# A change to a kernel

A Trainium2 kernel in Tile for eight cores. Each change is traced through the code before it is run; then its result is given, and at the end why.

## The inputs

From the reference program:

~~~python
kernel_name = 'mk_sandwich_d1_jaxref_r8_a65bbf'
~~~

The reference program's inputs, by name, type and shape, before any split over the cores:

~~~text
L0_attn_x: bfloat16 [4, 512, 256]
L0_attn_Wq: bfloat16 [256, 256]
L0_attn_Wk: bfloat16 [256, 256]
L0_attn_Wv: bfloat16 [256, 256]
L0_attn_Wo: bfloat16 [256, 256]
L0_ffn_gate_w: bfloat16 [16, 256]
L0_ffn_expert_gate_up: bfloat16 [16, 352, 256]
L0_ffn_expert_down: bfloat16 [16, 256, 176]
L0_ffn_shared_gate_up: bfloat16 [1408, 256]
L0_ffn_shared_down: bfloat16 [256, 704]
L0_ffn_shared_gate_vec: bfloat16 [1, 256]
~~~

## The kernel

This version passes the check below.

~~~python
import numpy as np
from concourse import mybir
import concourse.bass as bass
F16 = mybir.dt.float16
BF = mybir.dt.bfloat16
F32 = mybir.dt.float32
I32 = mybir.dt.int32
ACT = mybir.ActivationFunctionType
ALU = mybir.AluOpType
EPS = 1e-5
G8 = [list(range(8))]
NT = 28
def input_shard_spec():
    return {
        "L0_attn_x": (("core_a", "core_b"), None, None),
        "L0_ffn_expert_gate_up": (("core_a", "core_b", "hbm"), None, None),
        "L0_ffn_expert_down": (("core_a", "core_b", "hbm"), None, None),
    }
def _constants():
    ident = np.eye(128, dtype=np.float32)
    perm = np.zeros((128, 256), np.float32)
    for hd in range(8):
        for d in range(16):
            perm[16 * hd + d, 32 * hd + d] = 1.0
            if d % 2 == 0:
                perm[16 * hd + d + 1, 32 * hd + 16 + d] = -1.0
            else:
                perm[16 * hd + d - 1, 32 * hd + 16 + d] = 1.0
    r = np.arange(128)
    fold = ((r[:, None] // 32 == r[None, :] // 32) & (r[:, None] % 16 == r[None, :] % 16)).astype(np.float32)
    p88 = np.zeros((128, 88), np.float32)
    for e in range(2):
        for gu in range(2):
            for t in range(22):
                p88[44 * e + 22 * gu + t, 44 * (t // 11) + 22 * e + 11 * gu + t % 11] = 1.0
    c1 = np.concatenate([perm, ident], 1)
    c2 = np.concatenate([fold, p88], 1)
    inv = 10000.0 ** (-np.arange(0, 16, 2, dtype=np.float32) / 16.0)
    ang = np.arange(512, dtype=np.float32)[:, None] * inv[None, :].astype(np.float32)
    cos, sin = np.cos(ang), np.sin(ang)
    tab = np.zeros((128, 512), np.float32)
    for p in range(128):
        d = p % 32
        tab[p] = cos[:, d // 2] if d < 16 else sin[:, (d - 16) // 2]
    by_half = []
    for h in range(2):
        m = (np.arange(128)[:, None] <= 2 * np.arange(64)[None, :] + h).astype(np.float32)
        by_half.append(np.concatenate([tab[:, h::2], m], 1))
    f = np.float16
    return c1.astype(f), c2.astype(f), tab.astype(f), np.stack(by_half).astype(f)
def kernel(tc, ins, outs):
    nc = tc.nc
    ET = mybir.EngineType
    with tc.manual_schedule(engines={ET.PE, ET.Activation, ET.DVE}):
        _body(tc, nc, ins, outs)
def _body(tc, nc, ins, outs):
    c1_np, c2_np, tab_np, hq_np = _constants()
    c1_d = nc.inline_tensor(c1_np, name="c1")
    c2_d = nc.inline_tensor(c2_np, name="c2")
    tab_d = nc.inline_tensor(tab_np, name="rope")
    hq_d = nc.inline_tensor(hq_np, name="rope_half")
    x_d = ins["L0_attn_x"]
    out_d = outs[0]
    with tc.sbuf_pool(name="sb", bufs=1) as sb, tc.sbuf_pool(name="wk", bufs=3) as wk, \
            tc.psum_pool(name="ps", bufs=1) as ps:
        def big(name):
            return ps.tile([128, 2, 512], F32, name=name, tag="big", bufs=3)
        def one(name, tag="one"):
            return ps.tile([128, 512], F32, name=name, tag=tag, bufs=1)
        nc.scalar.preload_act_table_set("natural_log_exp_and_others")
        xt = [sb.tile([128, 2, 256], BF, name="xt%d" % t) for t in range(2)]
        c1 = sb.tile([128, 384], F16, name="c1")
        c2 = sb.tile([128, 216], F16, name="c2")
        tab = sb.tile([128, 512], F16, name="tab")
        wn = {nm: sb.tile([128, 2, 256], BF, name="w" + nm) for nm in ("k", "q", "v", "o")}
        def load_x(t):
            nc.sync.dma_start(out=xt[t][:], in_=x_d[0, 256 * t:256 * t + 256, :].rearrange("(j p) d -> p j d", p=128))
        def load_w(nm, eng):
            eng.dma_start(out=wn[nm][:], in_=ins["L0_attn_W" + nm].rearrange("(b p) i -> p b i", p=128))
        load_x(0)
        nc.scalar.dma_start(out=c1[:], in_=c1_d[:, :])
        load_x(1)
        load_w("q", nc.scalar)
        load_w("k", nc.scalar)
        nc.scalar.dma_start(out=tab[:], in_=tab_d[:, :])
        load_w("v", nc.scalar)
        warm = sb.tile([128, 512], BF, name="warm")
        nc.vector.memset(warm[:], 0.0)
        pid = nc.sync.partition_id()
        h = nc.sync.snap(pid % 2)
        hq = sb.tile([128, 320], F16, name="hq")
        nc.sync.dma_start(out=hq[:], in_=hq_d[bass.ds(h, 1)].rearrange("o p c -> (o p) c"))
        dve_h = nc.vector.snap(nc.vector.partition_id() % 2)
        VA = [sb.tile([128, 2, 16, 17], F16, name="VA%d" % t) for t in range(2)]
        eps = sb.tile([128, 1], F32, name="eps")
        nc.gpsimd.memset(eps[:], EPS)
        nc.gpsimd.dma_start(out=c2[:], in_=c2_d[:, :])
        for t in range(2):
            nc.gpsimd.memset(VA[t][:, :, :, 16:17], 1.0)
        gnat = sb.tile([88, 8, 256], BF, name="gnat")
        nc.sync.dma_start(out=gnat[:], in_=ins["L0_ffn_expert_gate_up"].rearrange("e (q j) h -> (e q) j h", j=8))
        snat = sb.tile([88, 2, 256], BF, name="snat")
        nc.sync.dma_start(out=snat[:], in_=ins["L0_ffn_shared_gate_up"].rearrange("(g c q) h -> c q g h", g=2, c=8)[bass.ds(pid, 1)].rearrange("o q g h -> (o q) g h"))
        dnat = sb.tile([128, 2, 2, 176], BF, name="dnat")
        for e in range(2):
            nc.gpsimd.dma_start(out=dnat[:, :, e, :], in_=ins["L0_ffn_expert_down"][e].rearrange("(hh p) i -> p hh i", p=128))
        sdnat = sb.tile([128, 2, 96], BF, name="sdnat")
        nc.gpsimd.memset(sdnat[:, :, 88:96], 0.0)
        nc.sync.dma_start(out=sdnat[:, :, 0:88], in_=ins["L0_ffn_shared_down"].rearrange("(hh p) (c q) -> c p hh q", p=128, c=8)[bass.ds(pid, 1)].rearrange("o p hh q -> (o p) hh q"))
        load_w("o", nc.sync)
        xq = sb.tile([128, 2, 256], BF, name="xq")
        nc.sync.dma_start(out=xq[:], in_=x_d[0].rearrange("(t p g) d -> g p t d", g=2, p=128)[bass.ds(h, 1)].rearrange("o p t d -> (o p) t d"))
        gw = sb.tile([17, 256], BF, name="gw")
        nc.sync.dma_start(out=gw[0:16, :], in_=ins["L0_ffn_gate_w"][:, :])
        nc.sync.dma_start(out=gw[16:17, :], in_=ins["L0_ffn_shared_gate_vec"][:, :])
        GS = sb.tile([128, 16, 4, 6], BF, name="GS")
        GA = [sb.tile([128, 16, 4, 11], BF, name="GA%d" % i) for i in range(2)]
        D = [sb.tile([128, 256], BF, name="D%d" % i) for i in range(4)]
        nc.gpsimd.memset(GS[:, 8:16, :, 5], 0.0)
        dre = sb.tile([128, 2, 22, 2, 8], BF, name="dre")
        perm = c1[:, 0:256]
        ident = c1[:, 256:384]
        fold = c2[:, 0:128]
        p88 = c2[0:88, 128:216]
        mask = hq[:, 256:320]
        def rsqrt_act(var, n, name):
            lv = wk.tile([128, n], F32, name="lv_" + name)
            nc.scalar.activation(out=lv[:], in_=var, func=ACT.Ln, bias=eps[:, 0:1])
            y = wk.tile([128, n], F32, name="rs_" + name)
            nc.scalar.activation(out=y[:], in_=lv[:], func=ACT.Exp, scale=-0.5)
            return y
        def rsqrt_dve(var, name):
            v = wk.tile([128, 1], F32, name="v_" + name)
            nc.vector.tensor_scalar(out=v[:], in0=var, scalar1=EPS, scalar2=256.0, op0=ALU.add, op1=ALU.mult)
            y = wk.tile([128, 1], F32, name="y_" + name)
            nc.vector.tensor_scalar(out=y[:].bitcast(I32), in0=v[:].bitcast(I32), scalar1=-0.5, scalar2=1597463007.0, op0=ALU.mult, op1=ALU.add)
            for c in (3.0, 12.0):
                a = wk.tile([128, 1], F32, name="a_" + name)
                nc.vector.scalar_tensor_tensor(out=a[:], in0=y[:], scalar=v[:, 0:1], in1=y[:], op0=ALU.mult, op1=ALU.mult)
                y2 = wk.tile([128, 1], F32, name="y2_" + name)
                nc.vector.scalar_tensor_tensor(out=y2[:], in0=a[:], scalar=c, in1=y[:], op0=ALU.subtract, op1=ALU.mult)
                y = y2
            return y
        def stats(src, mv, name):
            bs = wk.tile([128, 6], F32, name="bs_" + name)
            nc.vector.bn_stats(out=bs[:], in_=src)
            nc.vector.bn_aggr(out=mv, in_=bs[:])
        xn = [sb.tile([128, 2, 256], F16, name="xn%d" % t) for t in range(2)]
        xnT = [sb.tile([128, 2, 256], F16, name="xnT%d" % t) for t in range(2)]
        wT = {nm: sb.tile([128, 2, 512], BF, name="wT" + nm) for nm in ("k", "q")}
        wvT = sb.tile([128, 2, 256], BF, name="wvT")
        KT = [sb.tile([128, 4, 256], F16, name="KT%d" % t) for t in range(2)]
        QT = [sb.tile([128, 4, 128], F16, name="QT%d" % t) for t in range(2)]
        mv1 = [sb.tile([128, 2, 2], F32, name="mv1_%d" % t) for t in range(2)]
        rs1 = {}
        def ln1_stats(t):
            bss = []
            for j in range(2):
                bs = wk.tile([128, 6], F32, name="bs_x", tag="bs_x", bufs=4)
                nc.vector.bn_stats(out=bs[:], in_=xt[t][:, j, :])
                bss.append(bs)
            for j, bs in enumerate(bss):
                nc.vector.bn_aggr(out=mv1[t][:, j, :], in_=bs[:])
            rs1[t] = rsqrt_act(mv1[t][:, :, 1], 2, "x%d" % t)
        def ln1_apply(t):
            eng = nc.vector if t == 0 else nc.gpsimd
            for j in range(2):
                eng.tensor_scalar(out=xn[t][:, j, :], in0=xt[t][:, j, :], scalar1=mv1[t][:, j, 0:1], scalar2=rs1[t][:, j:j + 1],
                                        op0=ALU.subtract, op1=ALU.mult)
        def x_transpose(t):
            xp = one("xp")
            xpv = xp[:].bitcast(F16)[:, 0:512].rearrange("p (a b) -> p a b", a=2)
            for jj in range(2):
                for hh in range(2):
                    nc.tensor.transpose(xpv[:, hh, 128 * jj:128 * jj + 128], xn[t][:, jj, 128 * hh:128 * hh + 128], ident)
            nc.vector.tensor_copy(xnT[t][:], xpv)
        def w_prep(nm):
            wp = big("wp")
            for ih in range(2):
                for b in range(2):
                    nc.tensor.matmul(wp[:, ih, 256 * b:256 * b + 256], lhsT=wn[nm][:, b, 128 * ih:128 * ih + 128], rhs=perm, start=True, stop=True)
            nc.scalar.copy(wT[nm][:, 0, :], wp[:, 0, :])
            if nm == "q":
                nc.vector.tensor_copy(wT[nm][:, 1, :], wp[:, 1, :])
            else:
                nc.scalar.copy(wT[nm][:, 1, :], wp[:, 1, :])
        def wv_prep():
            wvp = one("wvp", "two")
            wvv = wvp[:].bitcast(F16)
            for b in range(2):
                for ih in range(2):
                    nc.tensor.transpose(wvv[:, 256 * ih + 128 * b:256 * ih + 128 * b + 128], wn["v"][:, b, 128 * ih:128 * ih + 128].bitcast(F16), ident)
            nc.scalar.copy(wvT[:], wvp[:].bitcast(BF)[:, 0:512].rearrange("p (a b) -> p a b", a=2))
        def q_proj(t):
            qp = big("qp")
            for g in range(4):
                for ih in range(2):
                    nc.tensor.matmul(qp[:, g // 2, 256 * (g % 2):256 * (g % 2) + 256], lhsT=wT["q"][:, ih, 128 * g:128 * g + 128],
                                     rhs=xnT[t][:, ih, :], start=(ih == 0), stop=(ih == 1))
            QA = wk.tile([128, 4, 128], F16, name="QA")
            src = qp[:].rearrange("p b (a c g) -> p g (b a) c", a=2, g=2)[:, bass.ds(dve_h, 1)].rearrange("p o a c -> p (o a) c")
            nc.vector.tensor_tensor(out=QA[:], in0=src, in1=hq[:, 128 * t:128 * t + 128].unsqueeze(1).to_broadcast([128, 4, 128]), op=ALU.mult)
            return QA
        def q_fold(t, QA):
            qs = one("qs", "two")
            nc.tensor.matmul(qs[:], lhsT=fold, rhs=QA[:].rearrange("p a b -> p (a b)"), start=True, stop=True)
            nc.scalar.mul(QT[t][:].rearrange("p a b -> p (a b)"), qs[:], 0.25)
        def k_proj(t):
            kp = big("kp")
            for g in range(4):
                for ih in range(2):
                    nc.tensor.matmul(kp[:, g // 2, 256 * (g % 2):256 * (g % 2) + 256], lhsT=wT["k"][:, ih, 128 * g:128 * g + 128],
                                     rhs=xnT[t][:, ih, :], start=(ih == 0), stop=(ih == 1))
            for g in (1, 3):
                nc.vector.tensor_tensor(out=KT[t][:, g - 1:g + 1, :], in0=kp[:, g // 2, :].rearrange("p (a c) -> p a c", a=2),
                                        in1=tab[:, 256 * t:256 * t + 256].unsqueeze(1).to_broadcast([128, 2, 256]), op=ALU.mult)
        def v_proj(t):
            vp = big("vp")[:, 0, :]
            for j in range(2):
                for ih in range(2):
                    nc.tensor.matmul(vp[:, 256 * j:256 * j + 256], lhsT=xnT[t][:, ih, 128 * j:128 * j + 128], rhs=wvT[:, ih, :], start=(ih == 0), stop=(ih == 1))
            nc.scalar.copy(VA[t][:, :, :, 0:16], vp.rearrange("p (j h d) -> p j h d", j=2, d=16))
        def prep_gate_up(hh):
            gp = big("gp")
            gv = gp[:].bitcast(F16)
            for j in range(8):
                nc.tensor.transpose(gv[:, 0, 88 * j:88 * j + 88], gnat[:, j, 128 * hh:128 * hh + 128].bitcast(F16), p88)
            for gu in range(2):
                nc.tensor.transpose(gv[:, 1, 88 * gu:88 * gu + 88], snat[:, gu, 128 * hh:128 * hh + 128].bitcast(F16), ident[0:88, 0:88])
            gb = gp[:].bitcast(BF)
            ssrc = gb[:, 1, 0:176].rearrange("p (g q) -> p g q", g=2)
            nc.vector.tensor_copy(GS[:, :, 2 * hh:2 * hh + 2, 0:5], ssrc[:, :, 0:80].rearrange("p g (m q) -> p q g m", m=5))
            nc.vector.tensor_copy(GS[:, 0:8, 2 * hh:2 * hh + 2, 5], ssrc[:, :, 80:88].rearrange("p g q -> p q g"))
            src = gb[:, 0, 0:704].rearrange("p (j r e c) -> p r e j c", j=8, r=2, e=2)
            for grp in range(2):
                dst = GA[grp][:, :, 2 * hh:2 * hh + 2, :].rearrange("p (e j) g t -> p e j (g t)", e=2)
                nc.vector.tensor_copy(dst, src[:, grp])
        def prep_down():
            for hh in range(2):
                nc.gpsimd.tensor_copy(dre[:, hh], dnat[:, hh].rearrange("p e (t j) -> p t e j", j=8))
            dp = big("dp")
            dv = dp[:].bitcast(F16)
            db = dp[:].bitcast(BF)
            for hh in range(2):
                nc.tensor.transpose(dv[0:96, 1, 128 * hh:128 * hh + 128], sdnat[:, hh, :].bitcast(F16), ident)
            for gr in range(3):
                n = (128, 128, 96)[gr]
                for hh in range(2):
                    src = dre[:, hh].rearrange("p t e j -> p (t e j)")[:, 128 * gr:128 * gr + n].bitcast(F16)
                    nc.tensor.transpose(dv[0:n, 0, 256 * gr + 128 * hh:256 * gr + 128 * hh + 128], src, ident)
            nc.vector.tensor_copy(D[3][0:96, :], db[0:96, 1, 0:256])
            for gr in range(3):
                n = (128, 128, 96)[gr]
                nc.vector.tensor_copy(D[gr][0:n, :], db[0:n, 0, 256 * gr:256 * gr + 256])
        GSall = sb.tile([128, 8 * 16, 4, 6], BF, name="GSall")
        GAall = [sb.tile([128, 8 * 16, 4, 11], BF, name="GAall%d" % i) for i in range(2)]
        DS = sb.tile([128, 6, 256], BF, name="DS")
        DA = sb.tile([128, 8, 256], BF, name="DA")
        DB = sb.tile([128, 8, 256], BF, name="DB")
        DC = sb.tile([128, 6, 256], BF, name="DC")
        def send_weights():
            gpat = "R p c -> S p R c"
            dpat = "R (t p) f -> S (R p) t f"
            def gop(dst, src):
                return (dst[:].rearrange("p (r q) a t -> p r (q a t)", r=8), src[:].rearrange("p q a t -> p (q a t)"), gpat, dst)
            sends = [gop(GSall, GS), (DS[:], D[3][0:96, :], dpat, DS), gop(GAall[0], GA[0]), (DA[:], D[0][:], dpat, DA),
                     gop(GAall[1], GA[1]), (DB[:], D[1][:], dpat, DB), (DC[:], D[2][0:96, :], dpat, DC)]
            with tc.collective(replica_groups=G8, shared_outs=[s[3][:] for s in sends], sems=7) as cc:
                incs = [cc.remote_dma_broadcast_einops(d, s, remote_sem=cc.sems[i], repeat=pat, sizes={"p": 16} if pat is dpat else None) for i, (d, s, pat, _) in enumerate(sends)]
                for i, s in enumerate(sends):
                    cc.wait_inc(cc.sems[i], incs[i], acquire=[s[3][:]])
        def w_gu(t, k, hh):
            if t >= 22:
                return GSall[:, :, 2 * hh + k, t - 22]
            return GAall[t // 11][:, :, 2 * hh + k, t % 11]
        def w_d(t):
            if t >= 22:
                return DS[:, t - 22, :]
            return (DA, DB, DC)[t // 8][:, t % 8, :]
        WoT = sb.tile([128, 2, 256], BF, name="WoT")
        gwT = sb.tile([128, 2, 17], BF, name="gwT")
        def wo_prep():
            op_ = one("op_", "two")
            ov = op_[:].bitcast(F16)
            for b in range(2):
                for hh in range(2):
                    nc.tensor.transpose(ov[:, 256 * hh + 128 * b:256 * hh + 128 * b + 128], wn["o"][:, b, 128 * hh:128 * hh + 128].bitcast(F16), ident)
            for hh in range(2):
                nc.tensor.transpose(ov[:, 512 + 32 * hh:512 + 32 * hh + 17], gw[:, 128 * hh:128 * hh + 128].bitcast(F16), ident[0:17, 0:17])
            ob_ = op_[:].bitcast(BF)
            nc.vector.tensor_copy(WoT[:], ob_[:, 0:512].rearrange("p (a b) -> p a b", a=2))
            nc.vector.tensor_copy(gwT[:], ob_[:, 512:576].rearrange("p (a b) -> p a b", a=2)[:, :, 0:17])
        NB = {0: (128, 64), 1: (128, 128, 128, 64)}
        W = {0: 192, 1: 448}
        def att_scores(t, g):
            res = []
            for pr in range(2):
                sx = big("sx")
                for kb in range(len(NB[t])):
                    n = NB[t][kb]
                    for i in range(2):
                        rows = slice(64 * pr + 32 * i, 64 * pr + 32 * i + 32)
                        nc.tensor.matmul(sx[:, i, 128 * kb:128 * kb + n], lhsT=KT[kb // 2][rows, g, 128 * (kb % 2):128 * (kb % 2) + 128], rhs=QT[t][rows, g, 128 - n:128],
                                         start=True, stop=True, tile_position=(64 * pr + 32 * i, 0))
                px = wk.tile([128, 2, W[t]], BF, name="px%d" % t, tag="px%d" % t, bufs=6)
                nc.scalar.activation(out=px[:], in_=sx[:, :, 0:W[t]], func=ACT.Exp)
                vx = px[:, :, W[t] - 192:W[t]].rearrange("p i (a c) -> p i a c", c=64)[:, :, 0:3:2, :]
                nc.vector.tensor_tensor(out=vx, in0=vx, in1=mask.unsqueeze(1).unsqueeze(1).to_broadcast([128, 2, 2, 64]), op=ALU.mult)
                res.append(px)
            return res
        def att_pv(t, g, pxs, po):
            nb = len(NB[t])
            for j in range(4):
                hd = 4 * g + j
                px, i = pxs[j // 2], j % 2
                for kb in range(nb):
                    n = NB[t][kb]
                    nc.tensor.matmul(po[128 - n:128, hd, 0:17], lhsT=px[:, i, 128 * kb:128 * kb + n], rhs=VA[kb // 2][:, kb % 2, hd, :],
                                     start=(kb == 0), stop=(kb == nb - 1), skip_group_check=True, tile_position=(0, 128 - n))
        x1 = [sb.tile([128, 256], F32, name="x1_%d" % t) for t in range(2)]
        x1c = [sb.tile([128, 256], F32, name="x1c_%d" % t) for t in range(2)]
        xn2T = [sb.tile([128, 2, 128], F16, name="xn2T%d" % t) for t in range(2)]
        cwsg = [sb.tile([128, 2, 128], BF, name="cwsg%d" % t) for t in range(2)]
        def rsqrt_steps(var, name, out):
            v = wk.tile([128, 1], F32, name="v_" + name)
            nc.vector.tensor_scalar(out=v[:], in0=var, scalar1=EPS, scalar2=256.0, op0=ALU.add, op1=ALU.mult)
            yield "D"
            y = wk.tile([128, 1], F32, name="y_" + name)
            nc.vector.tensor_scalar(out=y[:].bitcast(I32), in0=v[:].bitcast(I32), scalar1=-0.5, scalar2=1597463007.0, op0=ALU.mult, op1=ALU.add)
            yield "D"
            for c in (3.0, 12.0):
                a = wk.tile([128, 1], F32, name="a_" + name)
                nc.vector.scalar_tensor_tensor(out=a[:], in0=y[:], scalar=v[:, 0:1], in1=y[:], op0=ALU.mult, op1=ALU.mult)
                yield "D"
                y2 = wk.tile([128, 1], F32, name="y2_" + name)
                nc.vector.scalar_tensor_tensor(out=y2[:], in0=a[:], scalar=c, in1=y[:], op0=ALU.subtract, op1=ALU.mult)
                yield "D"
                y = y2
            out.append(y)
        def ln_steps(src, name, out):
            bs = wk.tile([128, 6], F32, name="bs_" + name)
            nc.vector.bn_stats(out=bs[:], in_=src)
            yield "D"
            mv = wk.tile([128, 2], F32, name="mv_" + name)
            nc.vector.bn_aggr(out=mv[:], in_=bs[:])
            yield "D"
            out.append(mv)
            yield from rsqrt_steps(mv[:, 1:2], name, out)
        def mid(t, po, use_exp):
            nm = "m%d" % t
            rc = wk.tile([128, 16], F32, name="rc")
            nc.vector.reciprocal(out=rc[:], in_=po[:, :, 16])
            yield "D"
            an = wk.tile([128, 256], F16, name="an")
            nc.vector.tensor_tensor(out=an[:].rearrange("p (h d) -> p h d", d=16), in0=po[:, :, 0:16], in1=rc[:].unsqueeze(2).to_broadcast([128, 16, 16]), op=ALU.mult)
            yield "D"
            tp = one("tp", "two")
            tv = tp[:].bitcast(F16)
            for kk in range(2):
                nc.tensor.transpose(tv[:, 128 * kk:128 * kk + 128], an[:, 128 * kk:128 * kk + 128], ident)
            yield "P"
            aT = wk.tile([128, 256], F16, name="aT")
            nc.vector.tensor_copy(aT[:], tv[:, 0:256])
            yield "D"
            wo = one("wo", "two")
            for kk in range(2):
                nc.tensor.matmul(wo[:, 0:256], lhsT=aT[:, 128 * kk:128 * kk + 128], rhs=WoT[:, kk, :], start=(kk == 0), stop=(kk == 1))
            yield "P"
            o1, o2 = [], []
            yield from ln_steps(wo[:, 0:256], "a" + nm, o1)
            mv, rs = o1
            nc.vector.scalar_tensor_tensor(out=x1[t][:], in0=wo[:, 0:256], scalar=rs[:, 0:1], in1=xq[:, t, :], op0=ALU.mult, op1=ALU.add)
            yield "D"
            yield from ln_steps(x1[t][:], "b" + nm, o2)
            mv2, rs2 = o2
            xn2 = wk.tile([128, 256], F16, name="xn2")
            nc.vector.tensor_scalar(out=xn2[:], in0=x1[t][:], scalar1=mv2[:, 0:1], scalar2=rs2[:, 0:1], op0=ALU.subtract, op1=ALU.mult)
            yield "D"
            tp = one("tp2", "two")
            tv = tp[:].bitcast(F16)
            for kk in range(2):
                nc.tensor.transpose(tv[:, 128 * kk:128 * kk + 128], xn2[:, 128 * kk:128 * kk + 128], ident)
            yield "P"
            nc.vector.tensor_copy(xn2T[t][:], tv[:, 0:256].rearrange("p (a b) -> p a b", a=2))
            yield "X"
            lg = one("lg", "two")
            for kk in range(2):
                nc.tensor.matmul(lg[:, 0:17], lhsT=xn2T[t][:, kk, :], rhs=gwT[:, kk, :], start=(kk == 0), stop=(kk == 1))
            yield "P"
            l = wk.tile([128, 17], F32, name="l")
            nc.vector.tensor_copy(l[:], lg[:, 0:17])
            yield "D"
            m8 = wk.tile([128, 8], F32, name="m8")
            nc.vector.max(out=m8[:], in_=l[:, 0:16])
            ls = wk.tile([128, 17], F32, name="ls")
            nc.vector.tensor_scalar(out=ls[:, 16:17], in0=l[:, 16:17], scalar1=-1.0, scalar2=None, op0=ALU.mult)
            yield "D"
            nc.vector.tensor_scalar(out=ls[:, 0:16], in0=l[:, 0:16], scalar1=m8[:, 0:1], scalar2=None, op0=ALU.subtract)
            e = wk.tile([128, 17], F32, name="e")
            if use_exp:
                nc.scalar.activation(out=e[:], in_=ls[:], func=ACT.Exp)
            else:
                nc.scalar.activation(out=e[:], in_=ls[:], func=ACT.Tanh, scale=0.5)
            m4 = wk.tile([128, 8], F32, name="m4")
            nc.vector.tensor_copy(m4[:, 0:4], m8[:, 0:4])
            nc.vector.memset(m4[:, 4:8], 3.0e38)
            yield "D"
            rl = wk.tile([128, 16], F32, name="rl")
            nc.vector.match_replace(out=rl[:], in_to_replace=m4[:], in_values=l[:, 0:16], imm_value=-3.0e38)
            yield "D"
            sel = wk.tile([128, 16], F32, name="sel")
            nc.vector.tensor_tensor(out=sel[:], in0=rl[:], in1=l[:, 0:16], op=ALU.not_equal)
            yield "D"
            cwx = wk.tile([128, 2, 128], F16, name="cwx")
            sg = wk.tile([128, 1], F32, name="sg")
            if use_exp:
                s1 = wk.tile([128, 1], F32, name="s1")
                nc.vector.tensor_scalar(out=s1[:], in0=e[:, 16:17], scalar1=1.0, scalar2=None, op0=ALU.add)
                yield "D"
                nc.vector.reciprocal(out=sg[:], in_=s1[:])
                ex = e
            else:
                dn = wk.tile([128, 16], F32, name="dn")
                nc.vector.tensor_scalar(out=dn[:], in0=e[:, 0:16], scalar1=-1.0, scalar2=1.0, op0=ALU.mult, op1=ALU.add)
                nc.vector.tensor_scalar(out=sg[:], in0=e[:, 16:17], scalar1=-0.5, scalar2=0.5, op0=ALU.mult, op1=ALU.add)
                yield "D"
                nc.vector.reciprocal(out=dn[:], in_=dn[:])
                yield "D"
                ex = wk.tile([128, 16], F32, name="ex")
                nc.vector.scalar_tensor_tensor(out=ex[:], in0=e[:, 0:16], scalar=1.0, in1=dn[:], op0=ALU.add, op1=ALU.mult)
            yield "D"
            nc.vector.tensor_copy(cwx[:, 1, :], sg[:].to_broadcast([128, 128]))
            w = wk.tile([128, 16], F32, name="w")
            sm = wk.tile([128, 1], F32, name="sm")
            nc.vector.scalar_tensor_tensor(out=w[:], in0=sel[:], scalar=1.0, in1=ex[:, 0:16], op0=ALU.mult, op1=ALU.mult, accum_out=sm[:])
            yield "D"
            rr = wk.tile([128, 1], F32, name="rr")
            nc.vector.reciprocal(out=rr[:], in_=sm[:])
            yield "D"
            nc.vector.tensor_scalar(out=cwx[:, 0, :].rearrange("p (e j) -> p e j", j=8), in0=w[:].unsqueeze(2).to_broadcast([128, 16, 8]), scalar1=rr[:, 0:1], scalar2=None, op0=ALU.mult)
            yield "D"
            cp = one("cp", "two")
            cv = cp[:].bitcast(F16)
            for a in (1, 0):
                nc.tensor.transpose(cv[:, 128 * a:128 * a + 128], cwx[:, a, :], ident)
            yield "P"
            nc.vector.tensor_copy(cwsg[t][:], cv[:, 0:256].rearrange("p (a b) -> p a b", a=2))
            yield "D"
            mr = wk.tile([128, 1], F32, name="mr")
            nc.vector.tensor_tensor(out=mr[:], in0=mv[:, 0:1], in1=rs[:], op=ALU.mult)
            nc.vector.tensor_scalar(out=x1c[t][:], in0=x1[t][:], scalar1=mr[:, 0:1], scalar2=None, op0=ALU.subtract)
            yield "D"
        def adv(gen, n):
            for _ in range(n):
                if next(gen, None) is None:
                    return
        def until(gen, label):
            for got in gen:
                if got == label:
                    return
        quads = [(22, 23, 24, 25), (26, 27, 0, 1)] + [tuple(range(2 + 4 * i, 6 + 4 * i)) for i in range(5)]
        def moe_up(t, qi):
            gu = big("gu")
            for k in range(2):
                for ti, tile in enumerate(quads[qi]):
                    for hh in range(2):
                        nc.tensor.matmul(gu[:, k, 128 * ti:128 * ti + 128], lhsT=w_gu(tile, k, hh), rhs=xn2T[t][:, hh, :], start=(hh == 0), stop=(hh == 1))
            return gu
        def moe_act(t, qi, gu):
            hs = wk.tile([128, 512], BF, name="hs", tag="hs", bufs=3)
            ht = wk.tile([128, 4, 128], BF, name="ht", tag="ht", bufs=3)
            h2 = wk.tile([128, 4, 128], BF, name="h2", tag="h2", bufs=3)
            nc.scalar.activation(out=hs[:], in_=gu[:, 0, :], func=ACT.Silu)
            nc.vector.tensor_tensor(out=ht[:].rearrange("p a b -> p (a b)"), in0=gu[:, 1, :], in1=hs[:], op=ALU.mult)
            return ht, h2
        def moe_scale(t, qi, ht, h2):
            for (a, b, which) in (((0, 4, 1),), ((0, 2, 1), (2, 4, 0)))[qi] if qi < 2 else ((0, 4, 0),):
                eng = nc.vector if t == 0 and qi < 3 else nc.gpsimd
                eng.tensor_tensor(out=h2[:, a:b, :], in0=ht[:, a:b, :], in1=cwsg[t][:, which, :].unsqueeze(1).to_broadcast([128, b - a, 128]), op=ALU.mult)
        def moe_down(t, qi, h2, y):
            for ti, tile in enumerate(quads[qi]):
                nc.tensor.matmul(y[:, 0:256], lhsT=h2[:, ti, :], rhs=w_d(tile), start=(qi == 0 and ti == 0), stop=(qi == 6 and ti == 3))
        every = [sb.tile([128, 8, 256], BF, name="every%d" % t) for t in range(2)]
        def final(t, y):
            mv = wk.tile([128, 2], F32, name="mvf")
            stats(y[:, 0:256], mv[:], "f")
            rs = rsqrt_act(mv[:, 1:2], 1, "f") if t == 1 else rsqrt_dve(mv[:, 1:2], "f")
            t0 = wk.tile([128, 256], F32, name="t0")
            nc.vector.tensor_scalar(out=t0[:], in0=y[:, 0:256], scalar1=mv[:, 0:1], scalar2=rs[:, 0:1], op0=ALU.subtract, op1=ALU.mult)
            ob = wk.tile([128, 256], BF, name="ob", tag="ob", bufs=2)
            nc.vector.tensor_tensor(out=ob[:], in0=t0[:], in1=x1c[t][:], op=ALU.add)
            with tc.collective(replica_groups=G8, shared_outs=[every[t][:]], sems=1) as cc:
                inc = cc.remote_dma_broadcast_einops(every[t][:], ob[:], remote_sem=cc.sems[0], repeat="R p f -> S p R f")
                cc.wait_inc(cc.sems[0], inc, acquire=[every[t][:]])
            nc.sync.dma_start(out=out_d[:, :, :].rearrange("b (t p h) d -> t p b (h d)", t=2, h=2)[t],
                              in_=every[t][:].rearrange("p (b h) d -> p b (h d)", h=2))
        wps = big("wps")
        for i in range(8):
            nc.tensor.matmul(wps[:, 0, :], lhsT=warm[:, 0:128], rhs=warm[:], start=True, stop=True)
        ln1_stats(0)
        ln1_stats(1)
        ln1_apply(0)
        w_prep("q")
        x_transpose(0)
        w_prep("k")
        ln1_apply(1)
        x_transpose(1)
        wv_prep()
        QA = q_proj(0)
        k_proj(0)
        q_fold(0, QA)
        poA = one("poA")
        poA_ = poA[:].rearrange("p (h d) -> p h d", d=32)
        pA = [att_scores(0, 0)]
        v_proj(0)
        QA = q_proj(1)
        pA.append(att_scores(0, 1))
        att_pv(0, 0, pA[0], poA_)
        k_proj(1)
        pA.append(att_scores(0, 2))
        att_pv(0, 1, pA[1], poA_)
        q_fold(1, QA)
        pA.append(att_scores(0, 3))
        att_pv(0, 2, pA[2], poA_)
        v_proj(1)
        pB = [att_scores(1, 0)]
        att_pv(0, 3, pA[3], poA_)
        mA = mid(0, poA_, True)
        adv(mA, 2)
        prep_gate_up(0)
        prep_gate_up(1)
        wo_prep()
        adv(mA, 2)
        prep_down()
        send_weights()
        adv(mA, 1)
        pB.append(att_scores(1, 1))
        poB = one("poB")
        poB_ = poB[:].rearrange("p (h d) -> p h d", d=32)
        att_pv(1, 0, pB[0], poB_)
        adv(mA, 9)
        pB.append(att_scores(1, 2))
        until(mA, "X")
        att_pv(1, 1, pB[1], poB_)
        adv(mA, 1)
        pB.append(att_scores(1, 3))
        gus = [moe_up(0, 0)]
        adv(mA, 8)
        att_pv(1, 2, pB[2], poB_)
        until(mA, "P")
        att_pv(1, 3, pB[3], poB_)
        adv(mA, 5)
        mB = mid(1, poB_, False)
        adv(mB, 2)
        ys = {}
        def moe(t, ups, gen, plan):
            hs = {}
            for qi in range(9):
                p = plan.get(qi, (0, 0, 0))
                if qi < 7:
                    if qi not in ups:
                        ups[qi] = moe_up(t, qi)
                    adv(gen, p[0])
                    ht, h2 = moe_act(t, qi, ups[qi])
                    adv(gen, p[1])
                    moe_scale(t, qi, ht, h2)
                    hs[qi] = h2
                if qi >= 2:
                    if qi == 2:
                        ys[t] = one("y%d" % t, "one" if t == 0 else "two")
                    moe_down(t, qi - 2, hs[qi - 2], ys[t])
                adv(gen, p[2])
        moe(0, {0: gus[0]}, mB, {0: (0, 0, 0), 1: (1, 1, 0), 2: (1, 2, 3), 3: (2, 2, 2), 4: (2, 2, 2), 5: (2, 2, 2), 6: (0, 0, 0), 7: (1, 1, 0)})
        ups = {0: moe_up(1, 0)}
        until(mB, "P")
        ups[1] = moe_up(1, 1)
        adv(mB, 100)
        def fin(t):
            final(t, ys[t])
            yield "D"
        moe(1, ups, fin(0), {1: (0, 1, 0)})
        nc.scalar.preload_act_table_set("natural_log_exp_and_others")
        final(1, ys[1])
~~~

## The check

Each version is built for the chip and then run in the instruction-level simulator with its race detector on. The run must end, and the outputs must be finite and agree with the reference within bounds. A version can fail by a data race, a semaphore race, a deadlock, NaN or inf, wrong values, a read of memory that it has not written, or a refusal by the build. The simulator fills memory that was never written with NaN and refuses most reads of bytes that still belong to an earlier tile. Tile gives a tile its slot at its first write; tiles of one tag take their slots in the order in which the code first writes them, while other ready work may be reordered; a deadlock over slots is found when the kernel is built. The race detector takes semaphore waits and drains, with what follows from them, as order. Queue order serves between TensorE's matmuls and transposes, except in the row-tile case below; on another engine it does not order a compute instruction's write after an earlier compute instruction's read, whatever the distance. It also counts as data races, when nothing orders them, two engines on one PSUM bank and 32-partition quadrant, reads included; two matmuls from different row tiles of one tiling mode into one bank and quadrant; and two Pool instructions in which different Q7 cores both read or both write the same 16 partitions, the cores being counted from each operand's start partition. A wait on an engine's compute instruction covers its earlier compute instructions. Most reads of SBUF or PSUM bytes last written under another tensor's name are refused, padding included.

## Change 1, to the kernel above

~~~diff
--- before.py
+++ after.py
@@ -98,21 +98,21 @@
         for t in range(2):
             nc.gpsimd.memset(VA[t][:, :, :, 16:17], 1.0)
         gnat = sb.tile([88, 8, 256], BF, name="gnat")
+        snat = sb.tile([88, 2, 256], BF, name="snat")
+        dnat = sb.tile([128, 2, 2, 176], BF, name="dnat")
+        sdnat = sb.tile([128, 2, 96], BF, name="sdnat")
+        xq = sb.tile([128, 2, 256], BF, name="xq")
+        gw = sb.tile([17, 256], BF, name="gw")
+        nc.sync.dma_start(out=snat[:], in_=ins["L0_ffn_shared_gate_up"].rearrange("(g c q) h -> c q g h", g=2, c=8)[bass.ds(pid, 1)].rearrange("o q g h -> (o q) g h"))
+        nc.sync.dma_start(out=sdnat[:, :, 0:88], in_=ins["L0_ffn_shared_down"].rearrange("(hh p) (c q) -> c p hh q", p=128, c=8)[bass.ds(pid, 1)].rearrange("o p hh q -> (o p) hh q"))
+        nc.gpsimd.memset(sdnat[:, :, 88:96], 0.0)
+        load_w("o", nc.sync)
         nc.sync.dma_start(out=gnat[:], in_=ins["L0_ffn_expert_gate_up"].rearrange("e (q j) h -> (e q) j h", j=8))
-        snat = sb.tile([88, 2, 256], BF, name="snat")
-        nc.sync.dma_start(out=snat[:], in_=ins["L0_ffn_shared_gate_up"].rearrange("(g c q) h -> c q g h", g=2, c=8)[bass.ds(pid, 1)].rearrange("o q g h -> (o q) g h"))
-        dnat = sb.tile([128, 2, 2, 176], BF, name="dnat")
         for e in range(2):
             nc.gpsimd.dma_start(out=dnat[:, :, e, :], in_=ins["L0_ffn_expert_down"][e].rearrange("(hh p) i -> p hh i", p=128))
-        sdnat = sb.tile([128, 2, 96], BF, name="sdnat")
-        nc.gpsimd.memset(sdnat[:, :, 88:96], 0.0)
-        nc.sync.dma_start(out=sdnat[:, :, 0:88], in_=ins["L0_ffn_shared_down"].rearrange("(hh p) (c q) -> c p hh q", p=128, c=8)[bass.ds(pid, 1)].rearrange("o p hh q -> (o p) hh q"))
-        load_w("o", nc.sync)
-        xq = sb.tile([128, 2, 256], BF, name="xq")
+        nc.gpsimd.dma_start(out=gw[0:16, :], in_=ins["L0_ffn_gate_w"][:, :])
+        nc.gpsimd.dma_start(out=gw[16:17, :], in_=ins["L0_ffn_shared_gate_vec"][:, :])
         nc.sync.dma_start(out=xq[:], in_=x_d[0].rearrange("(t p g) d -> g p t d", g=2, p=128)[bass.ds(h, 1)].rearrange("o p t d -> (o p) t d"))
-        gw = sb.tile([17, 256], BF, name="gw")
-        nc.sync.dma_start(out=gw[0:16, :], in_=ins["L0_ffn_gate_w"][:, :])
-        nc.sync.dma_start(out=gw[16:17, :], in_=ins["L0_ffn_shared_gate_vec"][:, :])
         GS = sb.tile([128, 16, 4, 6], BF, name="GS")
         GA = [sb.tile([128, 16, 4, 11], BF, name="GA%d" % i) for i in range(2)]
         D = [sb.tile([128, 256], BF, name="D%d" % i) for i in range(4)]
@@ -163,9 +163,8 @@
                 nc.vector.bn_aggr(out=mv1[t][:, j, :], in_=bs[:])
             rs1[t] = rsqrt_act(mv1[t][:, :, 1], 2, "x%d" % t)
         def ln1_apply(t):
-            eng = nc.vector if t == 0 else nc.gpsimd
             for j in range(2):
-                eng.tensor_scalar(out=xn[t][:, j, :], in0=xt[t][:, j, :], scalar1=mv1[t][:, j, 0:1], scalar2=rs1[t][:, j:j + 1],
+                nc.vector.tensor_scalar(out=xn[t][:, j, :], in0=xt[t][:, j, :], scalar1=mv1[t][:, j, 0:1], scalar2=rs1[t][:, j:j + 1],
                                         op0=ALU.subtract, op1=ALU.mult)
         def x_transpose(t):
             xp = one("xp")
@@ -220,38 +219,51 @@
                 for ih in range(2):
                     nc.tensor.matmul(vp[:, 256 * j:256 * j + 256], lhsT=xnT[t][:, ih, 128 * j:128 * j + 128], rhs=wvT[:, ih, :], start=(ih == 0), stop=(ih == 1))
             nc.scalar.copy(VA[t][:, :, :, 0:16], vp.rearrange("p (j h d) -> p j h d", j=2, d=16))
-        def prep_gate_up(hh):
-            gp = big("gp")
-            gv = gp[:].bitcast(F16)
-            for j in range(8):
-                nc.tensor.transpose(gv[:, 0, 88 * j:88 * j + 88], gnat[:, j, 128 * hh:128 * hh + 128].bitcast(F16), p88)
-            for gu in range(2):
-                nc.tensor.transpose(gv[:, 1, 88 * gu:88 * gu + 88], snat[:, gu, 128 * hh:128 * hh + 128].bitcast(F16), ident[0:88, 0:88])
-            gb = gp[:].bitcast(BF)
-            ssrc = gb[:, 1, 0:176].rearrange("p (g q) -> p g q", g=2)
-            nc.vector.tensor_copy(GS[:, :, 2 * hh:2 * hh + 2, 0:5], ssrc[:, :, 0:80].rearrange("p g (m q) -> p q g m", m=5))
-            nc.vector.tensor_copy(GS[:, 0:8, 2 * hh:2 * hh + 2, 5], ssrc[:, :, 80:88].rearrange("p g q -> p q g"))
-            src = gb[:, 0, 0:704].rearrange("p (j r e c) -> p r e j c", j=8, r=2, e=2)
+        def prep_shared():
+            sp_ = big("sp_")
+            sv, sbv = sp_[:].bitcast(F16), sp_[:].bitcast(BF)
+            for hh in range(2):
+                for gu in range(2):
+                    nc.tensor.transpose(sv[:, 0, 256 * hh + 88 * gu:256 * hh + 88 * gu + 88], snat[:, gu, 128 * hh:128 * hh + 128].bitcast(F16), ident[0:88, 0:88])
+                nc.tensor.transpose(sv[0:96, 1, 128 * hh:128 * hh + 128], sdnat[:, hh, :].bitcast(F16), ident)
+            yield "P"
+            for hh in range(2):
+                ssrc = sbv[:, 0, 256 * hh:256 * hh + 176].rearrange("p (g q) -> p g q", g=2)
+                nc.vector.tensor_copy(GS[:, :, 2 * hh:2 * hh + 2, 0:5], ssrc[:, :, 0:80].rearrange("p g (m q) -> p q g m", m=5))
+                nc.vector.tensor_copy(GS[:, 0:8, 2 * hh:2 * hh + 2, 5], ssrc[:, :, 80:88].rearrange("p g q -> p q g"))
+                yield "D"
+            nc.vector.tensor_copy(D[3][0:96, :], sbv[0:96, 1, 0:256])
+            yield "D"
+        def prep_gate_up():
+            gps = []
+            for hh in range(2):
+                gp = one("gp", "two") if hh == 0 else big("gp")[:, 0, :]
+                gv = (gp[:] if hh == 0 else gp).bitcast(F16)
+                for j in range(8):
+                    nc.tensor.transpose(gv[:, 88 * j:88 * j + 88], gnat[:, j, 128 * hh:128 * hh + 128].bitcast(F16), p88)
+                gps.append((gp[:] if hh == 0 else gp).bitcast(BF))
+                yield "P"
             for grp in range(2):
-                dst = GA[grp][:, :, 2 * hh:2 * hh + 2, :].rearrange("p (e j) g t -> p e j (g t)", e=2)
-                nc.vector.tensor_copy(dst, src[:, grp])
+                for hh in range(2):
+                    src = gps[hh][:, 0:704].rearrange("p (j r e c) -> p r e j c", j=8, r=2, e=2)
+                    dst = GA[grp][:, :, 2 * hh:2 * hh + 2, :].rearrange("p (e j) g t -> p e j (g t)", e=2)
+                    nc.vector.tensor_copy(dst, src[:, grp])
+                    yield "D"
         def prep_down():
             for hh in range(2):
                 nc.gpsimd.tensor_copy(dre[:, hh], dnat[:, hh].rearrange("p e (t j) -> p t e j", j=8))
-            dp = big("dp")
-            dv = dp[:].bitcast(F16)
-            db = dp[:].bitcast(BF)
-            for hh in range(2):
-                nc.tensor.transpose(dv[0:96, 1, 128 * hh:128 * hh + 128], sdnat[:, hh, :].bitcast(F16), ident)
+            dp = one("dp", "two")
+            dv, db = dp[:].bitcast(F16), dp[:].bitcast(BF)
             for gr in range(3):
                 n = (128, 128, 96)[gr]
                 for hh in range(2):
                     src = dre[:, hh].rearrange("p t e j -> p (t e j)")[:, 128 * gr:128 * gr + n].bitcast(F16)
-                    nc.tensor.transpose(dv[0:n, 0, 256 * gr + 128 * hh:256 * gr + 128 * hh + 128], src, ident)
-            nc.vector.tensor_copy(D[3][0:96, :], db[0:96, 1, 0:256])
+                    nc.tensor.transpose(dv[0:n, 256 * gr + 128 * hh:256 * gr + 128 * hh + 128], src, ident)
+            yield "P"
             for gr in range(3):
                 n = (128, 128, 96)[gr]
-                nc.vector.tensor_copy(D[gr][0:n, :], db[0:n, 0, 256 * gr:256 * gr + 256])
+                nc.vector.tensor_copy(D[gr][0:n, :], db[0:n, 256 * gr:256 * gr + 256])
+                yield "D"
         GSall = sb.tile([128, 8 * 16, 4, 6], BF, name="GSall")
         GAall = [sb.tile([128, 8 * 16, 4, 11], BF, name="GAall%d" % i) for i in range(2)]
         DS = sb.tile([128, 6, 256], BF, name="DS")
@@ -288,8 +300,8 @@
             for hh in range(2):
                 nc.tensor.transpose(ov[:, 512 + 32 * hh:512 + 32 * hh + 17], gw[:, 128 * hh:128 * hh + 128].bitcast(F16), ident[0:17, 0:17])
             ob_ = op_[:].bitcast(BF)
-            nc.vector.tensor_copy(WoT[:], ob_[:, 0:512].rearrange("p (a b) -> p a b", a=2))
-            nc.vector.tensor_copy(gwT[:], ob_[:, 512:576].rearrange("p (a b) -> p a b", a=2)[:, :, 0:17])
+            nc.scalar.copy(WoT[:], ob_[:, 0:512].rearrange("p (a b) -> p a b", a=2))
+            nc.scalar.copy(gwT[:], ob_[:, 512:576].rearrange("p (a b) -> p a b", a=2)[:, :, 0:17])
         NB = {0: (128, 64), 1: (128, 128, 128, 64)}
         W = {0: 192, 1: 448}
         def att_scores(t, g):
@@ -302,12 +314,14 @@
                         rows = slice(64 * pr + 32 * i, 64 * pr + 32 * i + 32)
                         nc.tensor.matmul(sx[:, i, 128 * kb:128 * kb + n], lhsT=KT[kb // 2][rows, g, 128 * (kb % 2):128 * (kb % 2) + 128], rhs=QT[t][rows, g, 128 - n:128],
                                          start=True, stop=True, tile_position=(64 * pr + 32 * i, 0))
-                px = wk.tile([128, 2, W[t]], BF, name="px%d" % t, tag="px%d" % t, bufs=6)
+                px = wk.tile([128, 2, W[t]], BF, name="px%d" % t, tag="px%d" % t, bufs=8)
                 nc.scalar.activation(out=px[:], in_=sx[:, :, 0:W[t]], func=ACT.Exp)
+                res.append(px)
+            return res
+        def att_mask(t, pxs):
+            for px in pxs:
                 vx = px[:, :, W[t] - 192:W[t]].rearrange("p i (a c) -> p i a c", c=64)[:, :, 0:3:2, :]
                 nc.vector.tensor_tensor(out=vx, in0=vx, in1=mask.unsqueeze(1).unsqueeze(1).to_broadcast([128, 2, 2, 64]), op=ALU.mult)
-                res.append(px)
-            return res
         def att_pv(t, g, pxs, po):
             nb = len(NB[t])
             for j in range(4):
@@ -346,7 +360,7 @@
             yield "D"
             out.append(mv)
             yield from rsqrt_steps(mv[:, 1:2], name, out)
-        def mid(t, po, use_exp):
+        def mid(t, po, use_exp=False):
             nm = "m%d" % t
             rc = wk.tile([128, 16], F32, name="rc")
             nc.vector.reciprocal(out=rc[:], in_=po[:, :, 16])
@@ -466,13 +480,6 @@
                     for hh in range(2):
                         nc.tensor.matmul(gu[:, k, 128 * ti:128 * ti + 128], lhsT=w_gu(tile, k, hh), rhs=xn2T[t][:, hh, :], start=(hh == 0), stop=(hh == 1))
             return gu
-        def moe_act(t, qi, gu):
-            hs = wk.tile([128, 512], BF, name="hs", tag="hs", bufs=3)
-            ht = wk.tile([128, 4, 128], BF, name="ht", tag="ht", bufs=3)
-            h2 = wk.tile([128, 4, 128], BF, name="h2", tag="h2", bufs=3)
-            nc.scalar.activation(out=hs[:], in_=gu[:, 0, :], func=ACT.Silu)
-            nc.vector.tensor_tensor(out=ht[:].rearrange("p a b -> p (a b)"), in0=gu[:, 1, :], in1=hs[:], op=ALU.mult)
-            return ht, h2
         def moe_scale(t, qi, ht, h2):
             for (a, b, which) in (((0, 4, 1),), ((0, 2, 1), (2, 4, 0)))[qi] if qi < 2 else ((0, 4, 0),):
                 eng = nc.vector if t == 0 and qi < 3 else nc.gpsimd
@@ -482,11 +489,17 @@
                 nc.tensor.matmul(y[:, 0:256], lhsT=h2[:, ti, :], rhs=w_d(tile), start=(qi == 0 and ti == 0), stop=(qi == 6 and ti == 3))
         every = [sb.tile([128, 8, 256], BF, name="every%d" % t) for t in range(2)]
         def final(t, y):
-            mv = wk.tile([128, 2], F32, name="mvf")
-            stats(y[:, 0:256], mv[:], "f")
-            rs = rsqrt_act(mv[:, 1:2], 1, "f") if t == 1 else rsqrt_dve(mv[:, 1:2], "f")
+            if t == 0:
+                o = []
+                yield from ln_steps(y[:, 0:256], "f0", o)
+                mv, rs = o
+            else:
+                mv = wk.tile([128, 2], F32, name="mvf")
+                stats(y[:, 0:256], mv[:], "f")
+                rs = rsqrt_act(mv[:, 1:2], 1, "f")
             t0 = wk.tile([128, 256], F32, name="t0")
             nc.vector.tensor_scalar(out=t0[:], in0=y[:, 0:256], scalar1=mv[:, 0:1], scalar2=rs[:, 0:1], op0=ALU.subtract, op1=ALU.mult)
+            yield "D"
             ob = wk.tile([128, 256], BF, name="ob", tag="ob", bufs=2)
             nc.vector.tensor_tensor(out=ob[:], in0=t0[:], in1=x1c[t][:], op=ALU.add)
             with tc.collective(replica_groups=G8, shared_outs=[every[t][:]], sems=1) as cc:
@@ -494,6 +507,7 @@
                 cc.wait_inc(cc.sems[0], inc, acquire=[every[t][:]])
             nc.sync.dma_start(out=out_d[:, :, :].rearrange("b (t p h) d -> t p b (h d)", t=2, h=2)[t],
                               in_=every[t][:].rearrange("p (b h) d -> p b (h d)", h=2))
+            yield "D"
         wps = big("wps")
         for i in range(8):
             nc.tensor.matmul(wps[:, 0, :], lhsT=warm[:, 0:128], rhs=warm[:], start=True, stop=True)
@@ -502,82 +516,103 @@
         ln1_apply(0)
         w_prep("q")
         x_transpose(0)
+        ln1_apply(1)
         w_prep("k")
-        ln1_apply(1)
         x_transpose(1)
         wv_prep()
+        pS = prep_shared()
+        adv(pS, 1)
         QA = q_proj(0)
+        adv(pS, 3)
         k_proj(0)
         q_fold(0, QA)
         poA = one("poA")
         poA_ = poA[:].rearrange("p (h d) -> p h d", d=32)
         pA = [att_scores(0, 0)]
         v_proj(0)
+        att_mask(0, pA[0])
+        pA.append(att_scores(0, 1))
         QA = q_proj(1)
-        pA.append(att_scores(0, 1))
         att_pv(0, 0, pA[0], poA_)
+        att_mask(0, pA[1])
+        pA.append(att_scores(0, 2))
         k_proj(1)
-        pA.append(att_scores(0, 2))
         att_pv(0, 1, pA[1], poA_)
+        att_mask(0, pA[2])
         q_fold(1, QA)
         pA.append(att_scores(0, 3))
         att_pv(0, 2, pA[2], poA_)
         v_proj(1)
         pB = [att_scores(1, 0)]
+        att_mask(0, pA[3])
+        wo_prep()
         att_pv(0, 3, pA[3], poA_)
-        mA = mid(0, poA_, True)
+        pG = prep_gate_up()
+        adv(pG, 2)
+        mA = mid(0, poA_)
         adv(mA, 2)
-        prep_gate_up(0)
-        prep_gate_up(1)
-        wo_prep()
-        adv(mA, 2)
-        prep_down()
-        send_weights()
+        adv(pG, 2)
+        pB.append(att_scores(1, 1))
         adv(mA, 1)
-        pB.append(att_scores(1, 1))
+        att_mask(1, pB[0])
+        adv(pG, 2)
+        adv(mA, 1)
         poB = one("poB")
         poB_ = poB[:].rearrange("p (h d) -> p h d", d=32)
+        adv(mA, 1)
         att_pv(1, 0, pB[0], poB_)
-        adv(mA, 9)
         pB.append(att_scores(1, 2))
+        adv(mA, 6)
+        att_mask(1, pB[1])
+        adv(mA, 3)
+        att_pv(1, 1, pB[1], poB_)
+        pB.append(att_scores(1, 3))
+        pD = prep_down()
+        adv(mA, 4)
+        adv(pD, 1)
+        adv(mA, 2)
+        att_mask(1, pB[2])
+        adv(pD, 3)
+        send_weights()
         until(mA, "X")
-        att_pv(1, 1, pB[1], poB_)
-        adv(mA, 1)
-        pB.append(att_scores(1, 3))
-        gus = [moe_up(0, 0)]
-        adv(mA, 8)
         att_pv(1, 2, pB[2], poB_)
-        until(mA, "P")
+        gus = {0: moe_up(0, 0)}
+        att_mask(1, pB[3])
         att_pv(1, 3, pB[3], poB_)
-        adv(mA, 5)
-        mB = mid(1, poB_, False)
+        adv(mA, 2)
+        mB = mid(1, poB_)
         adv(mB, 2)
-        ys = {}
-        def moe(t, ups, gen, plan):
-            hs = {}
-            for qi in range(9):
-                p = plan.get(qi, (0, 0, 0))
-                if qi < 7:
-                    if qi not in ups:
-                        ups[qi] = moe_up(t, qi)
-                    adv(gen, p[0])
-                    ht, h2 = moe_act(t, qi, ups[qi])
-                    adv(gen, p[1])
-                    moe_scale(t, qi, ht, h2)
-                    hs[qi] = h2
-                if qi >= 2:
-                    if qi == 2:
-                        ys[t] = one("y%d" % t, "one" if t == 0 else "two")
-                    moe_down(t, qi - 2, hs[qi - 2], ys[t])
+        gus[1] = moe_up(0, 1)
+        adv(mA, 100)
+        ys, h2s = {}, {}
+        plan = {1: (1, 0, 1), 2: (1, 0, 3), 3: (0, 2, 3), 4: (0, 2, 3), 5: (0, 2, 3), 6: (1, 1, 0), 7: (1, 1, 2), 8: (0, 3, 3), 9: (0, 3, 2)}
+        fplan = {10: (0, 1, 2), 11: (0, 2, 3), 12: (0, 2, 9)}
+        gen = mB
+        LAG = 3
+        for k in range(14 + LAG):
+            t, qi = k // 7, k % 7
+            if k == 10:
+                adv(mB, 100)
+                gen = final(0, ys[0])
+            p = plan.get(k, fplan.get(k, (0, 0, 0)))
+            if k < 14:
+                if k not in gus:
+                    gus[k] = moe_up(t, qi)
+                adv(gen, p[0])
+                hs = wk.tile([128, 512], BF, name="hs", tag="hs", bufs=4)
+                nc.scalar.activation(out=hs[:], in_=gus[k][:, 0, :], func=ACT.Silu)
+                adv(gen, p[1])
+                ht = wk.tile([128, 4, 128], BF, name="ht", tag="ht", bufs=5)
+                nc.vector.tensor_tensor(out=ht[:].rearrange("p a b -> p (a b)"), in0=gus[k][:, 1, :], in1=hs[:], op=ALU.mult)
                 adv(gen, p[2])
-        moe(0, {0: gus[0]}, mB, {0: (0, 0, 0), 1: (1, 1, 0), 2: (1, 2, 3), 3: (2, 2, 2), 4: (2, 2, 2), 5: (2, 2, 2), 6: (0, 0, 0), 7: (1, 1, 0)})
-        ups = {0: moe_up(1, 0)}
-        until(mB, "P")
-        ups[1] = moe_up(1, 1)
-        adv(mB, 100)
-        def fin(t):
-            final(t, ys[t])
-            yield "D"
-        moe(1, ups, fin(0), {1: (0, 1, 0)})
-        nc.scalar.preload_act_table_set("natural_log_exp_and_others")
-        final(1, ys[1])
+                h2 = wk.tile([128, 4, 128], BF, name="h2", tag="h2", bufs=6)
+                moe_scale(t, qi, ht, h2)
+                h2s[k] = h2
+            if k >= LAG:
+                kk = k - LAG
+                if kk % 7 == 0:
+                    ys[kk // 7] = one("y%d" % (kk // 7), "one" if kk == 0 else "two")
+                moe_down(kk // 7, kk % 7, h2s[kk], ys[kk // 7])
+            if k == 13:
+                nc.scalar.preload_act_table_set("natural_log_exp_and_others")
+        adv(final(1, ys[1]), 100)
~~~

### Trace

1. Hunks in order.
- Loads: tile creation is grouped, DMAs reordered, and the `gw` loads move to the Pool queue.
- `ln1_apply`: both halves now run on VectorE.
- Prep: `prep_gate_up` splits into generators `prep_shared` (tag `big`) and `prep_gate_up` (hh=0 in `two`, hh=1 in `big`). `prep_down` moves to tag `two`.
- `wo_prep`: its copies go to ScalarE.
- Attention: the mask leaves `att_scores` for `att_mask`, and px bufs go 6 to 8.
- `mid`: both calls take the Tanh branch.
- `moe_act` is inlined, with bufs hs 4, ht 5, h2 6.
- `final` becomes a generator.
- Driver: reordered, and both MoE halves run in one loop `for k in range(14 + LAG)`.

2. Loads. Does any new DMA collide with a write? `sdnat[:, :, 0:88]` (DMA) and `sdnat[:, :, 88:96]` (memset) are disjoint bytes. `gw[0:16]` and `gw[16:17]` are disjoint partitions. Every tile keeps its name and has a writer in the text before its reader. Closed.

3. `prep_shared`. In 2-byte elements bank 0 receives columns 256*hh + 88*gu, ending at 256+176 = 432 of 1024. Bank 1 receives 0:256 on partitions 0:96. The runs are even and 4-byte aligned, as the Trainium skill's PSUM page wants of a 2-byte transpose. The reads `ssrc = sbv[:, 0, 256 * hh:256 * hh + 176]` take exactly written columns, and come after all the transposes. `adv(pS, 1)` and `adv(pS, 3)` use its four yields, so GS and D[3] are complete.

4. `prep_gate_up`. It has six yields: P, P, then four D. The driver takes 2+2+2, so GA is complete before `send_weights()`. Is there a slot cycle? `gp` (hh=0) holds `two` until its grp=1 copy. The third step of `mA` writes `tp` in `two` before that copy stands in the text. On VectorE the order is rc, an, two grp-0 copies, `att_mask(1, pB[0])`, two grp-1 copies, then aT. The first six need nothing that TensorE issues after `tp`, since `pB[0]` comes from earlier scores. TensorE waits and VectorE frees the slot. No cycle. The hh=1 `gp` holds one of three `big` slots, and scores (1,1) get the other two through ScalarE exponentials.

5. `prep_down`. `adv(pD, 1)` and `adv(pD, 3)` use its four yields. `dp` takes `two` after `wo`, whose last reader is step 14 of `mid` (the x1 write). `mA` has reached 2+1+1+1+6+3 = 14 before `adv(mA, 4)`, so `wo` is free by then. `tp2` is step 24, after the three D copies. No cycle, and all of D is written before the send.

6. `wo_prep` on ScalarE reads PSUM in bf16 and writes SBUF, which the PSUM page allows for any read dtype. `WoT` is ready in the text before step 5 of `mA`. Closed.

7. Masks. Is each px masked before its `att_pv`? pA[0] to pA[3] each have `att_mask(0, ...)` above the matching `att_pv(0, ...)`. `att_mask(1, pB[0])` to `att_mask(1, pB[3])` stand above theirs as well. Eight tiles per px tag fit eight buffers. Yes.

8. Steps of `mid`, counted for the driver:
- 1 rc, 2 an, 3 tp, 4 aT, 5 wo.
- 6 to 13 `ln_steps` (two, plus six from `rsqrt_steps`), 14 x1.
- 15 to 22 second `ln_steps`, 23 xn2, 24 tp2, 25 X (`xn2T`).
- 26 lg, 27 l, 28 m8, 29 e/m4, 30 rl, 31 sel.
- 32 dn/sg, 33 reciprocal, 34 ex, 35 w, 36 rr, 37 cwx, 38 cp.
- 39 `nc.vector.tensor_copy(cwsg[t][:], ...)`, 40 x1c.

For t=0, `until(mA, "X")` reaches 25 before `moe_up(0, 0)`, and `adv(mA, 100)` finishes it before the loop. So `cwsg[0]` is written before k=0.

9. The same question for t=1: is `xn2T[1]` written before `moe_up(1, 0)` at k=7? `mB` starts at 2. k=1 `(1, 0, 1)` gives 4, k=2 `(1, 0, 3)` gives 8, k=3, 4 and 5 `(0, 2, 3)` give 13, 18 and 23, and k=6 `(1, 1, 0)` gives 25. Step 25 is X, so the activations are there just in time.

10. Is `cwsg[1]` written before its first reader? At k=7, t=1 and qi=0. The plan entry `7: (1, 1, 2)` takes `mB` to 26, 27 and then 29. Next comes `moe_scale(t, qi, ht, h2)`, called directly and not deferred. With qi=0 it takes `((0, 4, 1),)`, so the GpSimd instruction reads `in1=cwsg[t][:, which, :]`, that is `cwsg[1][:, 1, :]`. The only writer of `cwsg[1]` is step 39. At this point `mB` has done the routing exponent but not selection, weights, `cp` or the copy.

11. The next trips check the count. k=8 `(0, 3, 3)` takes `mB` from 29 to 32 and 35, and `moe_scale(1, 1)` reads both halves of `cwsg[1]`, still unwritten. k=9 `(0, 3, 2)` goes to 38 and 40, so only there does the write precede its reader. LAG delays `moe_down` alone, not the scale.

12. Can scheduling mend this? Dependencies follow the order of accesses in the text, so the later copy becomes a write after the read and is held behind it. `cwsg[1]` is a bufs=1 tile with its own name and no earlier write of any kind. The old driver ran `adv(mB, 100)` before `moe(1, ...)`; that call now stands under `if k == 10`, three trips too late.

13. Remaining places. `final(0, ys[0])` starts at k=10, after `moe_down` for kk=6 at k=9, so y0 is complete. y1 takes `two` at k=10 after `mB` ends. `final` has ten yields and gets 3+5+11, so it is exhausted. SBUF growth is near 11 KiB and the named tiles sum far below the limit.

14. Weighing. The prep, slot and mask changes close on the counts above. The k=7 and k=8 reads of `cwsg[1]` precede its only write on every schedule. The bytes are never-written memory, which the simulator fills with NaN, so NaN would follow in h2, but the unwritten read itself is met first. A builder complaint about a tile read before its first write is a smaller possibility. The forecast is a failure by reading memory that was never written.

Verdict before the run: it reads memory that it has not written, or goes out of bounds (chance of passing: 4 in 100).

### Result

The version read memory that it had not written, or went out of bounds.

~~~text
concourse.bass_interp.WorkerFailure: Worker process crashed during simulation: 1 (exit code 1), 2 (exit code 1), 3 (exit code 1), 4 (exit code 1), 5 (exit code 1), 6 (exit code 1), 7 (exit code 1), 8 (exit code 1)
Worker 1 raised RuntimeError: Attempt to read data for sbuf tensor cwsg1_191 (id: 63) accessed memory that's uninitialized
(The other workers' errors are in this exception's `raised`, and on stderr.)
~~~

## Trying a fix

Steps 10 and 11 found this fault. The message's `cwsg1_191` is `cwsg[1]`; workers 1 to 8 all crash. Both early readers need mending: trip k=7 and trip k=8. Deferring their scales to k=9, after `mB` reaches 40, keeps the merged loop; finishing `mB` early would undo its interleaving.

~~~diff
--- before.py
+++ after.py
@@ -585,5 +585,5 @@
         gus[1] = moe_up(0, 1)
         adv(mA, 100)
-        ys, h2s = {}, {}
+        ys, h2s, pend = {}, {}, []
         plan = {1: (1, 0, 1), 2: (1, 0, 3), 3: (0, 2, 3), 4: (0, 2, 3), 5: (0, 2, 3), 6: (1, 1, 0), 7: (1, 1, 2), 8: (0, 3, 3), 9: (0, 3, 2)}
         fplan = {10: (0, 1, 2), 11: (0, 2, 3), 12: (0, 2, 9)}
@@ -606,7 +606,11 @@
                 nc.vector.tensor_tensor(out=ht[:].rearrange("p a b -> p (a b)"), in0=gus[k][:, 1, :], in1=hs[:], op=ALU.mult)
                 adv(gen, p[2])
-                h2 = wk.tile([128, 4, 128], BF, name="h2", tag="h2", bufs=6)
-                moe_scale(t, qi, ht, h2)
-                h2s[k] = h2
+                pend.append((k, ht))
+                if k not in (7, 8):
+                    for sk, sht in pend:
+                        h2 = wk.tile([128, 4, 128], BF, name="h2", tag="h2", bufs=6)
+                        moe_scale(sk // 7, sk % 7, sht, h2)
+                        h2s[sk] = h2
+                    pend = []
             if k >= LAG:
                 kk = k - LAG
~~~

At k=9 the advances of 3 and 2 take `mB` from 35 to 40, past the copy of step 39, before the scales of trips 7, 8 and 9. Three waiting `ht` tiles fit its five buffers, `h2` keeps its order in six, and `moe_down` first needs `h2s[7]` at k=10. No slot cycle appears. The remaining risk is a race or wrong value elsewhere in the large change, hidden by the crash. Chance of passing: 85 in 100.

The patched version passed the check.

The run confirms that deferring the scales of k=7 and k=8 removes the failing read, and that the rest of the change passes the check; the patched version was not run on a chip. It cures the fault and adds no order beyond what `cwsg[1]` already requires. It gives up scaling trips 7 and 8 within their own trips, so three trips' scales fall together at k=9. No other place needs mending.

## Why change 1 failed

The rule comes from the code: a read that stands in the text before its tile's only write cannot be mended by a dependency. What protected `moe_scale` in the first kernel was `adv(mB, 100)` before `moe(1, ...)`. A chip would be harmed too (not run): it would multiply by leftover SBUF bytes, since neither the shared gate nor the routing weights have yet been copied into `cwsg[1]`.

The trace in hindsight. Step 10 decided it, and the recount of `mid` agrees with step 8 (25 X, 39 copy, 40 last); steps 9 to 11 agree with the plan.

Step 10 is false in one phrase, "has done the routing exponent": with `use_exp=False`, step 29 computes only the Tanh, and the exponential `ex` is formed from it at step 34. Its finding stands, since the copy is step 39 with `use_exp=False`. Step 4 holds: with the mask counted as one entry, the sixth entry of its list is the hh=0 grp-1 copy, which frees `two`, and all six depend only on earlier TensorE work. Step 12 rested on how dependencies follow the text; the result bears it out. The slot doubts of steps 4 and 5 are settled by the patched version, which keeps those lines and passes. The try's forecast named a hidden second fault as its risk; none showed.

To carry over. When two passes are merged into one loop with a generator stepped by a plan, count its yields up to the last write that each reader needs, and compare that with the count reached where the first such reader stands, whether in the trip's own body or in a helper that it calls.
